# A change to a kernel

A Trainium2 kernel in raw Bass. Each change is traced through the code before it is run; then its result is given, and at the end why.

## The inputs

The reference program's inputs, by name, type and shape:

~~~text
dense_ctx: float32 [2048, 16]
ids: int32 [2048, 32]
tbl_0: float32 [125000, 32]
tbl_1: float32 [1000, 32]
tbl_2: float32 [1000, 32]
tbl_3: float32 [12500, 32]
tbl_4: float32 [1000, 32]
tbl_5: float32 [1000, 32]
tbl_6: float32 [1250, 32]
tbl_7: float32 [1250, 32]
tbl_8: float32 [1250, 32]
tbl_9: float32 [125000, 32]
tbl_10: float32 [12500, 32]
tbl_11: float32 [125000, 32]
tbl_12: float32 [12500, 32]
tbl_13: float32 [12500, 32]
tbl_14: float32 [1250, 32]
tbl_15: float32 [1250, 32]
tbl_16: float32 [1000, 32]
tbl_17: float32 [125000, 32]
tbl_18: float32 [125000, 32]
tbl_19: float32 [12500, 32]
tbl_20: float32 [1250, 32]
tbl_21: float32 [1250, 32]
tbl_22: float32 [1000, 32]
tbl_23: float32 [1250, 32]
tbl_24: float32 [125000, 32]
tbl_25: float32 [125000, 32]
tbl_26: float32 [12500, 32]
tbl_27: float32 [1250, 32]
tbl_28: float32 [1000, 32]
tbl_29: float32 [1250, 32]
tbl_30: float32 [1000, 32]
tbl_31: float32 [1000, 32]
W_top1: float32 [145, 512]
b_top1: float32 [512]
W_top2: float32 [512, 256]
b_top2: float32 [256]
W_top3: float32 [256, 1]
L0_rec_W0: float32 [128, 1024]
L0_rec_b0: float32 [128]
L0_rec_W1: float32 [128, 2048]
L0_rec_b1: float32 [128]
L0_rec_W2: float32 [1, 2048]
L0_rec_b2: float32 [1]
~~~

## The kernel

This version passes the check below. Parts that the changes do not touch are left out, as marked.

~~~python
import concourse.bass as bass
from concourse import mybir
from contextlib import ExitStack
def build(nc, dense_ctx, ids, tables, W_top1, b_top1, W_top2, b_top2, W_top3,
          W0, b0, W1, b1, W2, b2, out):
    f32 = mybir.dt.float32
    f32r = mybir.dt.float32r
    i32 = mybir.dt.int32
    ALU = mybir.AluOpType
    ACT = mybir.ActivationFunctionType
    AX = mybir.AxisListType
    BATCH, F = ids.shape
    D = tables[0].shape[1]
    ND = dense_ctx.shape[1]
    O = W0.shape[0]
    H = O // 2
    P = 128
    NBLK = BATCH // P
    DS = 8
    SPB = D // DS
    NSUP = NBLK * SPB
# ... lines 22 to 49 stand in the diff
            return ctx.enter_context(nc.sbuf_tensor(name, shape, dt))
        def ps(name, shape):
            return ctx.enter_context(nc.psum_tensor(name, shape, f32))
        def sem(name):
            return ctx.enter_context(nc.semaphore(name))
        ids_all = sb("ids_all", [P, NBLK * F], i32)
# ... lines 56 to 77 stand in the diff
        zs = sb("zs", [P, BATCH])
        zsx = sb("zsx", [64, BATCH])
        NPL, NCU = KIND.count(PLAIN), KIND.count(CUT)
# ... lines 81 to 87 stand in the diff
        wt3 = sb("wt3", [P, M2])
        b0c = sb("b0c", [P, 1])
        b1c = sb("b1c", [P, 1])
        b2c = sb("b2c", [4, 1])
        bt1 = sb("bt1", [P, M1])
# ... lines 93 to 99 stand in the diff
        w0p = stage[:, F * F + 2 * H * F:F * F + 2 * H * F + N0 * P]
        h1 = stage[:, 0:M1 * HW].rearrange("p (m c) -> p m c", m=M1)
        h2 = stage[:, M1 * HW:(M1 + M2) * HW].rearrange("p (m c) -> p m c", m=M2)
        y = stage[0:1, (M1 + M2) * HW:(M1 + M2) * HW + BATCH]
        Z0 = ps("Z0", [P, W])
        Z1 = ps("Z1", [P, W])
        TP = ps("TP", [P, 2 * HW])
        G = ps("G", [P, HW])
        S = ps("S", [P, HW])
        ids_in = sem("ids_in")
        w_in = sem("w_in")
        small_in = sem("small_in")
        const_ready = sem("const_ready")
# ... lines 113 to 122 stand in the diff
        t_done = sem("t_done")
        t_evac = sem("t_evac")
        dense_ready = sem("dense_ready")
        plain_done = sem("plain_done")
        raw_done = sem("raw_done")
        high_done = sem("high_done")
        low_done = sem("low_done")
# ... lines 130 to 136 stand in the diff
        zs_low = sem("zs_low")
        zs_high = sem("zs_high")
        g_done = sem("g_done")
        v_done = sem("v_done")
        s_done = sem("s_done")
        r_ready = sem("r_ready")
        r_free = sem("r_free")
        zs_ready = sem("zs_ready")
        top1_done = sem("top1_done")
# ... lines 146 to 151 left out
        def count(kind, n, s, last, p):
            return n * (SPB * KIND.count(kind)) + fixed(kind, s, last, p)
        def fixed(kind, s, last, p):
            l0 = KIND[N1:].count(kind)
            return 2 * l0 + s * KIND.count(kind) + KIND[:p].count(kind) \
                - (l0 if last and s == SPB - 1 else 0)
        def window(s, last, into):
            yield from ((s, p) for p in range(into, STEP if more(s, last) else N1))
            if not (last and s == SPB - 1):
                yield from ((s + 1, p) for p in range(into))
        def more(s, last):
            return not (last and s + 2 >= SPB)
        block = ctx.enter_context(nc.Block())
        @block.sync
        def _(sp):
            sp.dma_start(ids_all[:, :].rearrange("p (n f) -> p n f", f=F),
                         ids.rearrange("(n p) f -> p n f", p=P)).then_inc(ids_in, 16)
            sp.dma_start(w0s, W0).then_inc(w_in, 16)
            sp.dma_start(w1s[0:H, :], W1[H:O, :]).then_inc(w_in, 16)
            sp.dma_start(w1s[H:O, :], W1[0:H, :]).then_inc(w_in, 16)
            loads = [
                (dense_all[:, :].rearrange("p (n f) -> p n f", f=ND),
                 dense_ctx.rearrange("(n p) f -> p n f", p=P)),
                (b0c[:, :], b0.rearrange("(p a) -> p a", a=1)),
# ... lines 176 to 182 stand in the diff
                (wt3[:, :], W_top3.rearrange("(k p) a -> p (k a)", p=P)),
                (bt1[:, :], b_top1.rearrange("(k p) -> p k", p=P)),
                (bt2[:, :], b_top2.rearrange("(k p) -> p k", p=P)),
            ]
# ... lines 187 to 208 stand in the diff
            def held():
                pool.sem_inc(pool_held, 1)
            def gather(m, fields):
                held()
                for f in fields:
                    nc.gpsimd.indirect_dma_start(
                        e_gather[:, f * D:(f + 1) * D], None, tables[f],
# ... lines 216 to 221 stand in the diff
            gather(0, range(F))
            nc.gpsimd.memset(ident[:, :], 0.0).then_inc(pool_step, 1)
            pool.wait_ge(pool_step, 2)
            nc.gpsimd.affine_select(out=ident[:, :], in_=ident[:, :], compare_op=ALU.not_equal,
                                    fill=1.0, base=0, pattern=[[-1, P]], channel_multiplier=1)\
                .then_inc(const_ready, 1)
            nc.gpsimd.memset(zsx[:, :], 0.0).then_inc(const_ready, 1)
            nc.gpsimd.memset(sel4[:, :], 0.0).then_inc(pool_step, 1)
# ... lines 230 to 260 stand in the diff
            def add_direct(rows, count, slot, m, s):
                dst, src = zs[rows, bass.ds(m * P, P)], dsum[rows, slot, :]
                held()
                if s == 0:
                    nc.gpsimd.tensor_copy(dst, src).then_inc(count, 1)
                else:
                    nc.gpsimd.tensor_tensor(dst, dst, src, ALU.add).then_inc(count, 1)
                pool.wait_ge(count, m * SPB + (s + 1))
            def add_both(n, s, last):
                pool.wait_ge(summed, n * SPB + (s + 3))
                add_direct(lo, zs_low, s % 2, n, s)
                if more(s, last):
                    add_direct(hi, zs_high, s % 2, n + (s + 2) // SPB, (s + 2) % SPB)
            def add_layer2(n, s):
                rows = slice(32, 36)
                pool.wait_ge(r_ready, n * SPB + (s + 1))
                if s == 0:
                    held()
                    nc.gpsimd.tensor_copy(acc2[rows, :], r2[rows, :]).then_inc(r_free, 1)
                else:
                    nc.gpsimd.tensor_tensor(acc2[rows, :], acc2[rows, :], r2[rows, :], ALU.add)\
                        .then_inc(r_free, 1)
                pool.wait_ge(r_free, n * SPB + (1 + s + 1))
                if s == SPB - 1:
                    held()
# ... lines 286 to 299 stand in the diff
                        gather(n + 2, SPREAD[s])
                    add_both(n, s, last)
                    add_layer2(n, s)
                return at
            for g in range(2):
                pool.wait_ge(summed, g + 1)
                add_direct(hi, zs_high, g, 0, g)
            with pool.Fori(0, NBLK - 2) as n:
                one_block(n, n * BLOCK + BEGUN, True, True, False)
            at = one_block(NBLK - 2, (NBLK - 2) * BLOCK + BEGUN, True, False, False)
            one_block(NBLK - 1, at, False, False, True)
        @block.scalar
# ... lines 312 to 337 stand in the diff
                nc.scalar.activation(direct[H:O, :], Z0[H:O, :], ACT.Relu,
                                     bias=b0c[H:O, :]).then_inc(d0_ready, 1)
            def high_part(n_before, fix):
                act.wait_ge(raw_done, n_before + (fix + 1))
                act.wait_ge(used[CUT], n_before + (fix + 1))
                nc.scalar.activation(high[:, fix % RING[CUT], :], raw[:, fix % NRAW, :], ACT.Copy)\
                    .then_inc(high_done, 1)
            def high_parts(n, last, tiles):
                for s, p in tiles:
                    if KIND[p] == CUT:
# ... lines 348 to 359 stand in the diff
                evac_z0(g, g, (g + 1) * l0[KIND[-1]], 1 if g else None)
            high_parts(0, False, [(0, p) for p in range(HI_IN)])
            def one_block(n, last):
                for s in range(SPB):
                    g = n * SPB + s
                    tiles = list(window(s, last, HI_IN))
                    lead = HI_IN - PE_IN
                    for p in range(PE_IN, N1):
# ... lines 368 to 377 stand in the diff
                                count(KIND[N1 - 1], n, s, last, N1) + RING[KIND[N1 - 1]])
# ... lines 379 to 386 stand in the diff
                                n * SPB + (s + 2))
                        tiles = tiles[-lead:]
                    high_parts(n, last, tiles)
                    act.wait_ge(s_done, g + 1)
                    act.wait_ge(r_free, g + 1)
                    nc.scalar.activation(r2[32:36, :], S[0:4, 0:QW], ACT.Relu,
                                         bias=b2c[:, :]).then_inc(r_ready, 1)
            with act.Fori(0, NBLK - 1) as n:
                one_block(n, False)
            one_block(NBLK - 1, True)
            with act.Fori(0, BATCH // HW) as c:
                for m in range(M1):
                    act.wait_ge(top1_done, c * M1 + (m + 1))
                    src = (Z0, Z1)[m // 2][:, m % 2 * HW:(m % 2 + 1) * HW]
                    nc.scalar.activation(h1[:, m, :], src, ACT.Relu, bias=bt1[:, m:m + 1])\
                        .then_inc(h1_ready, 1)
                for m in range(M2):
                    act.wait_ge(top2_done, c * M2 + (m + 1))
                    nc.scalar.activation(h2[:, m, :], TP[:, m * HW:(m + 1) * HW], ACT.Relu,
                                         bias=bt2[:, m:m + 1]).then_inc(h2_ready, 1)
                act.wait_ge(top3_done, c + 1)
                nc.scalar.activation(y[:, bass.ds(c * HW, HW)], G[0:1, :], ACT.Copy).then_inc(y_ready, 1)
# ... lines 409 to 483 stand in the diff
                        .then_inc(plain_done, 1)
                    low_part()
                else:
# ... lines 487 to 498 stand in the diff
                                        AX.X, ALU.add).then_inc(summed, 1)
            def tiles_of(n, last, tiles):
# ... lines 501 to 516 stand in the diff
            low_part()
            def one_block(n, last):
                for s in range(SPB):
                    tiles_of(n, last, window(s, last, DVE_IN))
                    low_part()
                    dve.wait_ge(g_done, n * SPB + (s + 1))
                    nc.vector.tensor_tensor(v2[:, :], G[:, 0:QW], xq[:, s, :], ALU.mult)\
                        .then_inc(v_done, 1)
                    dve.wait_ge(d1_ready, n * SPB + (s + 1))
                    if more(s, last):
                        dve.wait_ge(d0_ready, n * SPB + (s + 3))
                        dve.wait_ge(zs_high, n * SPB + (s + 1))
                        sum_direct(slice(0, O), s % 2)
                    else:
                        dve.wait_ge(zs_low, n * SPB + (s - 1))
                        sum_direct(slice(0, H), s % 2)
            with dve.Fori(0, NBLK - 1) as n:
                one_block(n, False)
            one_block(NBLK - 1, True)
        @block.tensor
# ... lines 537 to 544 stand in the diff
            last.then_inc(w_turned, 1)
            for t in range(N1):
                bank = (Z1, TP)[t // 8]
                last = nc.tensor.transpose(bank[:, t % 8 * O:(t % 8 + 1) * O], w1p[:, t * P:(t + 1) * P],
# ... lines 549 to 570 stand in the diff
                kind = KIND[p]
                w = KIND[:p].count(kind)
# ... lines 573 to 578 stand in the diff
                    if done is not None:
                        pe.wait_ge(done, n_before + (fix + 1))
                    for b in range(2):
                        cols = slice(b * HW, (b + 1) * HW)
                        last = nc.tensor.matmul(Z[:, cols], wt[:, w, :], features[:, slot, cols],
# ... lines 584 to 596 stand in the diff
                for t in range(N0):
                    kind = KIND[N1 + t]
# ... lines 599 to 608 stand in the diff
                    pe.wait_ge(z1h_ready, n * SPB + (s + 1))
                if p == N1:
                    pe.wait_ge(d0_ready, n * SPB + (s + 2))
                tile(n * (SPB * KIND.count(KIND[p])), fixed(KIND[p], s, last, p), p)
            for p in range(PE_IN):
                tile_of(0, 0, False, p)
            def one_block(n, last):
                for s in range(SPB):
                    after = (s, N1 + 1) if more(s, last) else (s + 1, 1)
                    for here, p in window(s, last, PE_IN):
                        tile_of(n, here, last, p)
# ... lines 620 to 626 stand in the diff
                    if last and s == SPB - 1:
                        layer2_products(n, s)
                    pe.wait_ge(v_done, n * SPB + (s + 1))
                    nc.tensor.matmul(S[0:4, 0:QW], sel4[:, :], v2[:, :], start=True, stop=True)\
                        .then_inc(s_done, 1)
            with pe.Fori(0, NBLK - 1) as n:
                one_block(n, False)
            one_block(NBLK - 1, True)
            pe.wait_ge(zs_ready, NBLK)
            pe.wait_ge(zs_low, NSUP)
            pe.wait_ge(zs_high, NSUP)
            pe.wait_ge(dense_ready, NBLK)
            pe.wait_ge(z1h_ready, NSUP + 1)
            with pe.Fori(0, BATCH // HW) as c:
                for m in range(M1):
                    dst = (Z0, Z1)[m // 2][:, m % 2 * HW:(m % 2 + 1) * HW]
                    nc.tensor.matmul(dst, wt1a[:, m * P:(m + 1) * P], zs[:, bass.ds(c * HW, HW)],
                                     start=True, stop=False)
                    nc.tensor.matmul(dst, wt1b[:, m * P:(m + 1) * P], zsx[:, bass.ds(c * HW, HW)],
                                     start=False, stop=True).then_inc(top1_done, 1)
                for k in range(M1):
                    pe.wait_ge(h1_ready, c * M1 + (k + 1))
                    for m in range(M2):
                        last = nc.tensor.matmul(TP[:, m * HW:(m + 1) * HW], wt2[:, k, m * P:(m + 1) * P],
# ... lines 651 to 653 left out
                for k in range(M2):
                    pe.wait_ge(h2_ready, c * M2 + (k + 1))
                    last = nc.tensor.matmul(G[0:1, :], wt3[:, k:k + 1], h2[:, k, :],
                                            start=(k == 0), stop=(k == M2 - 1))
                last.then_inc(top3_done, 1)
_INS = (["dense_ctx", "ids"] + [f"tbl_{f}" for f in range(32)]
        + ["W_top1", "b_top1", "W_top2", "b_top2", "W_top3"]
        + [f"L0_rec_{w}" for w in ("W0", "b0", "W1", "b1", "W2", "b2")])
def kernel(**inputs):
# ... lines 663 to 668 left out
    for name in _INS:
        a = _np.ascontiguousarray(inputs[name])
        arrays[f"in_{name}"] = a
        aps[name] = nc.dram_tensor(f"in_{name}", a.shape, _mybir.dt.from_np(a.dtype), kind="ExternalInput").ap()
    batch = inputs["ids"].shape[0]
    out = nc.dram_tensor("out_y", (batch, 1), _mybir.dt.float32, kind="ExternalOutput").ap()
# ... lines 675 to 678 left out
~~~

## The check

Each version is built for the chip and then run in the instruction-level simulator with its race detector on. The run must end, and the outputs must be finite and agree with the reference within bounds. A version can fail by a data race, a semaphore race, a deadlock, NaN or inf, wrong values, a read of memory that it has not written, or a refusal by the build. The simulator fills memory that was never written with NaN and refuses most reads of bytes that still belong to an earlier tile. The race detector takes semaphore waits and drains, with what follows from them, as order. Queue order serves between TensorE's matmuls and transposes, except in the row-tile case below; on another engine it does not order a compute instruction's write after an earlier compute instruction's read, whatever the distance. It also counts as data races, when nothing orders them, two engines on one PSUM bank and 32-partition quadrant, reads included; two matmuls from different row tiles of one tiling mode into one bank and quadrant; and two Pool instructions in which different Q7 cores both read or both write the same 16 partitions, the cores being counted from each operand's start partition. A wait on an engine's compute instruction covers its earlier compute instructions. Most reads of SBUF or PSUM bytes last written under another tensor's name are refused, padding included.

## Change 1, to the kernel above

~~~diff
--- before.py
+++ after.py
@@ -22,28 +22,43 @@
     W = DS * P
     HW = W // 2
     QW = W // 4
-    NA, NC, NBJ = F // 8, F // 16, H // 16
+    OFF = (0, 0, F // 2, F // 2)
+    FAR = (3, 7, 11, 15)
+    NX, NH = 4, 4
+    TURN = 4
     T1, T2 = W_top1.shape[1], W_top2.shape[1]
     M1, M2 = T1 // P, T2 // P
-    ARR = [("v", 0, 1), ("v", 2, 3), ("u", 1, 3), ("v", 1, 3)] + [("u", i, i) for i in range(NA)]
-    NS = len(ARR) - NA
-    L0 = [(2, 3), (NS, 0), (NS, 1), (NS + 1, 1), (NS + 2, 1)]
-    L1 = [(i, j) for i in range(NA) for j in range(NBJ)]
+    L1 = [(i, t) for i in range(NX) for t in range(NH)]
+    L0 = [0, None, 1, 2, 3]
     N0, N1 = len(L0), len(L1)
     STEP = N1 + N0
     PLAIN, CUT = 0, 1
-    KIND = [CUT if p % 2 else PLAIN for p in range(N1)] + [PLAIN, PLAIN, CUT, PLAIN, PLAIN]
+    CUTS = (1, 4, 7, 10, 13)
+    FOLD = N1 + L0.index(None)
+    KIND = [CUT if p in CUTS or p == FOLD else PLAIN for p in range(STEP)]
     RING = [3, 3]
     NRAW = 2
     assert all(SPB * KIND.count(k) % RING[k] == 0 for k in (PLAIN, CUT))
     assert SPB * KIND.count(CUT) % NRAW == 0
-    GRP = 1 + 2 * len(ARR) + 1
-    assert GRP % 2 == 0
+    GRP = 2
     PE_IN, DVE_IN, HI_IN = 5, 7, 7
-    AFTER = {PE_IN: [0]} | {PE_IN + 1 + i: [1 + 2 * i, 2 + 2 * i] for i in range(len(ARR))}
-    AFTER[max(AFTER) + 1] = [GRP - 1]
-    assert max(AFTER) < N1
-    ROT = 2 * (NBJ - 1)
+    AFTER = {PE_IN: [0], PE_IN + 1: [1]}
+    def runs(n, f):
+        start = 0
+        for p in range(1, n + 1):
+            if p == n or any(b != a + 1 for a, b in zip(f(p - 1), f(p))):
+                yield start, p - start
+                start = p
+    def x_row(i, p):
+        b, r = divmod(p, 32)
+        return (r + OFF[b] + (FAR[b] if i is None else i)) % F
+    def PIECES(t):
+        k = TURN * t
+        return [(0, k, P - 16), (P - 16, P - 16 + k, 16 - k), (P - k, 0, k)]
+    NPIECES = 3 * (NH - 1)
+    NARR = 1 + 3 + sum(1 for i in L0 if i is not None for b in range(4) for _ in
+                       runs(32, lambda r: (x_row(i, 32 * b + r), x_row(None, 32 * b + r)))) \
+        + sum(1 for i, t in L1 for _ in runs(P, lambda p: (x_row(i, p), (p + TURN * t) % H)))
     ctx = ExitStack()
     with ctx:
         def sb(name, shape, dt=f32):
@@ -56,22 +71,20 @@
         ids_cur = sb("ids_cur", [P, F], i32)
         dense_all = sb("dense_all", [P, NBLK * ND])
         e_gather = sb("e_gather", [P, F * D])
-        e_work = sb("e_work", [P, 2 * F * D], f32r)
+        e_work = sb("e_work", [P, D, P])
         dense_work = sb("dense_work", [P, ND])
-        x2 = sb("x2", [P, HW], f32r)
-        sel = sb("sel", [P, len(ARR), P], f32r)
-        sel_q = sb("sel_q", [P, 2, P], f32r)
-        xs = sb("xs", [P, NS, W])
-        xa = sb("xa", [P, 2, NA, W])
+        xs = sb("xs", [P, 2, NX, W])
+        y_arr = sb("y_arr", [P, W])
+        xm = sb("xm", [P, W])
         xq = sb("xq", [P, 4, QW])
-        hb = sb("hb", [P, 2, NBJ, W])
+        hs = sb("hs", [P, 2, NH, W])
         plain = sb("plain", [P, RING[PLAIN], W])
         raw = sb("raw", [P, NRAW, W])
         high = sb("high", [P, RING[CUT], W], f32r)
         low = sb("low", [P, RING[CUT], W], f32r)
         direct = sb("direct", [P, W])
         dsum = sb("dsum", [P, 2, P])
-        z1h = sb("z1h", [P, W])
+        z1h = sb("z1h", [P, HW])
         v2 = sb("v2", [P, QW])
         r2 = sb("r2", [P, QW])
         acc2 = sb("acc2", [P, QW])
@@ -81,7 +94,7 @@
         w_plain = sb("w_plain", [P, NPL, O])
         w_high = sb("w_high", [P, NCU, O], f32r)
         w_low = sb("w_low", [P, NCU, O], f32r)
-        w2t = sb("w2t", [P, F])
+        w2q = sb("w2q", [P, 2, P])
         wt1a = sb("wt1a", [P, T1])
         wt1b = sb("wt1b", [64, T1])
         wt2 = sb("wt2", [P, M1, T2])
@@ -93,7 +106,7 @@
         bt2 = sb("bt2", [P, M2])
         ident = sb("ident", [P, P])
         sel4 = sb("sel4", [P, 4])
-        stage = hb[:, :, :, :].rearrange("p a b c -> p (a b c)")
+        stage = hs[:, :, :, :].rearrange("p a b c -> p (a b c)")
         w0s = stage[:, 0:F * F]
         w1s = stage[:, F * F:F * F + H * F]
         w1p = stage[:, F * F + H * F:F * F + 2 * H * F]
@@ -113,10 +126,9 @@
         pool_step = sem("pool_step")
         gathered = sem("gathered")
         pool_held = sem("pool_held")
-        pe_held = sem("pe_held")
+        sp_held = sem("sp_held")
         e_ready = sem("e_ready")
         w_arranged = sem("w_arranged")
-        sel_ready = sem("sel_ready")
         w_turned = sem("w_turned")
         w_cut = sem("w_cut")
         w_ready = sem("w_ready")
@@ -130,7 +142,9 @@
         used = [sem("plain_used"), sem("cut_used")]
         h_ready = sem("h_ready")
         d0_ready = sem("d0_ready")
-        b_rot = [sem("b_rot0"), sem("b_rot1")]
+        y_in = sem("y_in")
+        x_in = [None] + [sem(f"x_in{i}") for i in range(1, NX)]
+        h_in = [sem("h_in0"), sem("h_in1")]
         z1h_ready = sem("z1h_ready")
         d1_ready = sem("d1_ready")
         summed = sem("summed")
@@ -176,7 +190,6 @@
                 (b1c[0:H, :], b1[H:O].rearrange("(p a) -> p a", a=1)),
                 (b1c[H:O, :], b1[0:H].rearrange("(p a) -> p a", a=1)),
                 (b2c[:, :], b2.rearrange("(p a) -> p a", a=1).to_broadcast([4, 1])),
-                (w2t[H:O, :], W2.rearrange("a (h m) -> (a h) m", m=F)),
                 (wt1a[0:H, :], W_top1[H:2 * H, :]),
                 (wt1a[H:O, :], W_top1[0:H, :]),
                 (wt2[:, :, :], W_top2.rearrange("(k p) n -> p k n", p=P)),
@@ -187,22 +200,66 @@
             for dst, src in loads:
                 sp.dma_start(dst, src, allow_slow_non_contiguous=dst.shape[-1] < 8)\
                     .then_inc(small_in, 16)
-            sp.wait_ge(const_ready, 1)
+            sp.wait_ge(const_ready, 2)
+            w2v = W2.rearrange("a (h m) -> (a h) m", m=F)
+            for q in range(4):
+                half, c = divmod(q, 2)
+                for at, n in runs(F, lambda r: (x_row(0, 32 * q + r),)):
+                    m = x_row(0, 32 * q + at)
+                    sp.dma_start(w2q[half * H:(half + 1) * H, c, 32 * q + at:32 * q + at + n],
+                                 w2v[:, m:m + n]).then_inc(small_in, 16)
             sp.dma_start(wt1b[0:ND, :], W_top1[2 * H + 1:2 * H + 1 + ND, :]).then_inc(small_in, 16)
             sp.dma_start(wt1b[32:36, :], W_top1[2 * H:2 * H + 1, :].to_broadcast([4, T1])).then_inc(small_in, 16)
-            with sp.Fori(0, NSUP // 2) as pair:
-                for slot in range(2):
-                    sp.wait_ge(h_ready, pair * 4 + (2 * slot + 2))
-                    for j in range(1, NBJ):
-                        sp.dma_start(hb[0:P - 16 * j, slot, j, :], hb[16 * j:P, slot, 0, :])\
-                            .then_inc(b_rot[slot], 16)
-                        sp.dma_start(hb[P - 16 * j:P, slot, j, :], hb[0:16 * j, slot, 0, :])\
-                            .then_inc(b_rot[slot], 16)
+            def wait(semaphore, value):
+                sp.wait_ge(semaphore, value)
+                sp.sem_inc(sp_held, 1)
+            def spread_x(slot, m, y_used, x_used):
+                x0 = xs[:, slot, 0, :]
+                wait(t_evac, m * GRP + GRP)
+                y_used()
+                for b in range(4):
+                    src = 64 * (b // 2) + FAR[b]
+                    sp.dma_start(y_arr[32 * b:32 * b + 32, :], x0[src:src + 32, :]).then_inc(y_in, 16)
+                for half in range(2):
+                    sp.dma_start(xm[64 * half:64 * half + 64, :], x0[64 - 64 * half:128 - 64 * half, :])\
+                        .then_inc(y_in, 16)
+                for i in range(1, NX):
+                    x_used(i)
+                    for b in range(4):
+                        src = 64 * (b // 2) + i
+                        sp.dma_start(xs[32 * b:32 * b + 32, slot, i, :], x0[src:src + 32, :])\
+                            .then_inc(x_in[i], 16)
+            def spread_h(slot, m):
+                wait(h_ready, m * 2 + 2)
+                for t in range(1, NH):
+                    for dst, src, n in PIECES(t):
+                        sp.dma_start(hs[dst:dst + n, slot, t, :], hs[src:src + n, slot, 0, :])\
+                            .then_inc(h_in[slot], 16)
+            for m in range(2):
+                def y_used():
+                    if m:
+                        sp.wait_ge(plain_done, KIND[N1:].count(PLAIN))
+                        sp.wait_ge(raw_done, KIND[N1:].count(CUT))
+                spread_x(m, m, y_used, lambda i: None)
+                spread_h(m, m)
+            def one_block(n, last):
+                for s in range(SPB):
+                    if not more(s, last):
+                        continue
+                    def products(p):
+                        wait(plain_done, count(PLAIN, n, s, last, p))
+                        wait(raw_done, count(CUT, n, s, last, p))
+                    spread_x(s % 2, n * SPB + (s + 2), lambda: products(0),
+                             lambda i: products(NH * (i + 1)))
+                    spread_h(s % 2, n * SPB + (s + 2))
+            with sp.Fori(0, NBLK - 1) as n:
+                one_block(n, False)
+            one_block(NBLK - 1, True)
             sp.wait_ge(y_ready, BATCH // HW)
             sp.dma_start(out.rearrange("b a -> a b"), y).then_inc(y_out, 16)
             sp.wait_ge(y_out, 16)
-        NSMALL = 14 * 16
-        READY = SPB + 1
+        NSMALL = (13 + 6) * 16
+        READY = 4
         @block.gpsimd
         def _(pool):
             pool.sem_inc(r_free, 1)
@@ -216,6 +273,7 @@
                         bass.IndirectOffsetOnAxis(ids_cur[:, f:f + 1], 0)).then_inc(gathered, 16)
                 pool.wait_ge(gathered, m * (16 * F) + 16 * (fields[-1] + 1))
             nc.gpsimd.memset(wt1b[:, :], 0.0).then_inc(const_ready, 1)
+            nc.gpsimd.memset(w2q[:, :, :], 0.0).then_inc(const_ready, 1)
             pool.wait_ge(ids_in, 16)
             nc.gpsimd.tensor_copy(ids_cur[:, :], ids_all[:, 0:F]).then_inc(pool_step, 1)
             pool.wait_ge(pool_step, 1)
@@ -230,31 +288,26 @@
             pool.wait_ge(pool_step, 3)
             for q in range(4):
                 nc.gpsimd.memset(sel4[32 * q:32 * q + 32, q:q + 1], 1.0).then_inc(const_ready, 1)
-            eg = e_gather[:, :].rearrange("p (f s h e) -> p s h e f", s=SPB, h=2, e=4)
-            ew = e_work[:, :].rearrange("p (s e h t f) -> p s h e t f", s=SPB, h=2, e=4, t=2)
-            def split(m, at):
-                for sup in range(SPB):
-                    nc.gpsimd.tensor_copy(ew[:, sup, :, :, 0, :], eg[:, sup, :, :, :])\
-                        .then_inc(pool_step, 1)
-                at += SPB
-                pool.wait_ge(pool_step, at)
-                for sup in range(SPB):
-                    nc.gpsimd.tensor_tensor(ew[:, sup, :, :, 1, :], eg[:, sup, :, :, :],
-                                            ew[:, sup, :, :, 0, :].bitcast(f32), ALU.subtract)\
-                        .then_inc(e_ready, 1)
+            eg = e_gather[:, :].rearrange("p (f d) -> p d f", d=D)
+            def arrange(m):
+                for half, first, to in ((0, 0, 0), (1, F // 2, 0), (1, 0, F // 2)):
+                    n = F - first if half == 0 else F // 2
+                    dst = e_work[:, :, 64 * half:64 * half + 64].rearrange("p d (b r) -> p d b r", b=2)
+                    src = eg[:, :, first:first + n].unsqueeze(2).to_broadcast([P, D, 2, n])
+                    nc.gpsimd.tensor_copy(dst[:, :, :, to:to + n], src).then_inc(e_ready, 1)
                 nc.gpsimd.tensor_copy(dense_work[:, :], dense_all[:, bass.ds(m * ND, ND)])\
                     .then_inc(e_ready, 1)
                 pool.wait_ge(e_ready, m * READY + READY)
-                return at
             def fetch_ids(m, at):
                 nc.gpsimd.tensor_copy(ids_cur[:, :], ids_all[:, bass.ds(m * F, F)])\
                     .then_inc(pool_step, 1)
                 at += 1
                 pool.wait_ge(pool_step, at)
                 return at
-            pool.wait_ge(const_ready, 7)
+            pool.wait_ge(const_ready, 8)
             pool.wait_ge(small_in, NSMALL)
-            at = fetch_ids(1, split(0, 3))
+            arrange(0)
+            at = fetch_ids(1, 3)
             gather(1, range(F))
             BEGUN = at
             lo, hi = slice(0, H), slice(H, O)
@@ -286,14 +339,14 @@
                     nc.gpsimd.tensor_tensor(zsx[rows, bass.ds(n * P, P)], acc2[rows, 0:P],
                                             acc2[rows, P:2 * P], ALU.add).then_inc(zs_ready, 1)
                     pool.wait_ge(zs_ready, n + 1)
-            BLOCK = SPB + 1
+            BLOCK = 1
             SPREAD = {1: range(0, 8), 2: range(8, 20), 3: range(20, F)}
             def one_block(n, at, copy, fetch, last):
                 for s in range(SPB):
                     if s == 1 and copy:
                         pool.wait_ge(t_done, n * (SPB * GRP) + ((SPB - 1) * GRP + 1))
                         held()
-                        at = split(n + 1, at)
+                        arrange(n + 1)
                     if s == 1 and fetch:
                         at = fetch_ids(n + 2, at)
                     if fetch and s in SPREAD:
@@ -312,26 +365,20 @@
         def _(act):
             def evac_t(slot, q, gi, n_dense):
                 act.wait_ge(t_done, gi + (q + 1))
-                src = TP[:, q % 2 * HW:(q % 2 + 1) * HW]
-                a, second = divmod(q - 1, 2)
-                half = slice(second * HW, (second + 1) * HW)
-                if q == 0:
-                    dst = x2[:, :]
-                elif q < 1 + 2 * NS:
-                    dst = xs[:, a, half]
-                elif q < GRP - 1:
-                    dst = xa[:, slot % 2, a - NS, half]
-                else:
-                    dst = xq[:, slot % 4, :]
-                    if n_dense is not None:
-                        nc.scalar.activation(zsx[0:ND, bass.ds(n_dense * P, P)],
-                                             src[0:ND, QW:QW + P], ACT.Copy).then_inc(dense_ready, 1)
-                    src = src[:, 0:QW]
-                nc.scalar.activation(dst, src, ACT.Copy).then_inc(t_evac, 1)
+                if q == 0 and n_dense is not None:
+                    nc.scalar.activation(zsx[0:ND, bass.ds(n_dense * P, P)],
+                                         S[0:ND, QW:QW + P], ACT.Copy).then_inc(dense_ready, 1)
+                for c in range(2):
+                    rows = slice(32 * (2 * q + c), 32 * (2 * q + c) + 32)
+                    nc.scalar.activation(xq[rows, slot, :],
+                                         TP[rows, q * HW + c * QW:q * HW + (c + 1) * QW], ACT.Copy)
+                half = slice(q * HW, (q + 1) * HW)
+                nc.scalar.activation(xs[:, slot % 2, 0, half], TP[:, half], ACT.Copy)\
+                    .then_inc(t_evac, 1)
             def evac_z0(slot, g, tiles, sums):
                 act.wait_ge(used[KIND[-1]], tiles + RING[KIND[-1]])
                 for part in range(2):
-                    nc.scalar.activation(hb[part * H:(part + 1) * H, slot, 0, :], Z0[0:H, :], ACT.Relu,
+                    nc.scalar.activation(hs[part * H:(part + 1) * H, slot, 0, :], Z0[0:H, :], ACT.Relu,
                                          bias=b0c[0:H, :]).then_inc(h_ready, 1)
                 if sums is not None:
                     act.wait_ge(summed, sums)
@@ -348,12 +395,10 @@
                         high_part(n * (SPB * KIND.count(CUT)), fixed(CUT, s, last, p))
             act.sem_inc(z1h_ready, 1)
             act.wait_ge(small_in, NSMALL)
-            act.wait_ge(const_ready, 7)
+            act.wait_ge(const_ready, 8)
             l0 = [KIND[N1:].count(k) for k in (PLAIN, CUT)]
             for g in range(2):
                 for q in range(GRP):
-                    if g and q == 1:
-                        act.wait_ge(plain_done, l0[PLAIN])
                     evac_t(g, q, g * GRP, 0 if g == 0 else None)
                 for c in range(l0[CUT]):
                     high_part(0, g * l0[CUT] + c)
@@ -368,10 +413,9 @@
                         if tiles and (more(s, last) or p + lead < N1):
                             high_parts(n, last, [tiles.pop(0)])
                         for q in AFTER.get(p, []) if more(s, last) else []:
-                            i, second = divmod(q - 1 - 2 * NS, 2)
-                            if 0 <= i < NA and second == 0:
+                            if q == 0:
                                 for kind, done in ((PLAIN, plain_done), (CUT, raw_done)):
-                                    act.wait_ge(done, count(kind, n, s, last, NBJ * (i + 1)))
+                                    act.wait_ge(done, count(kind, n, s, last, NH))
                             evac_t((s + 2) % 4, q, n * (SPB * GRP) + (s + 2) * GRP,
                                    n + 1 if s + 2 == SPB else None)
                     act.wait_ge(used[KIND[N1 - 1]],
@@ -379,8 +423,11 @@
                     act.wait_ge(summed, n * SPB + (s + 2))
                     nc.scalar.activation(direct[0:H, :], Z1[0:H, :], ACT.Relu,
                                          bias=b1c[0:H, :]).then_inc(d1_ready, 1)
-                    nc.scalar.activation(z1h[H:O, :], Z1[H:O, :], ACT.Relu,
-                                         bias=b1c[H:O, :]).then_inc(z1h_ready, 1)
+                    for half in range(2):
+                        last_half = nc.scalar.activation(
+                            z1h[half * H:(half + 1) * H, :], Z1[H:O, half * HW:(half + 1) * HW],
+                            ACT.Relu, bias=b1c[H:O, :])
+                    last_half.then_inc(z1h_ready, 1)
                     high_parts(n, last, tiles[:-lead] if more(s, last) else [])
                     if more(s, last):
                         evac_z0(s % 2, n * SPB + (s + 2), count(KIND[-1], n, s, last, STEP),
@@ -409,75 +456,63 @@
         @block.vector
         def _(dve):
             dve.wait_ge(w_in, 3 * 16)
-            w0v = w0s.rearrange("o (a b) -> o a b", b=F)
-            for t, (ua, va) in enumerate(L0):
-                dst = w0p[:, t * P:(t + 1) * P].rearrange("o (u h v) -> o u h v", h=2, v=8)
-                for h in range(2):
-                    a, b = 8 * ARR[ua][1 + h], 8 * ARR[va][1 + h]
-                    one = w0v[:, a:a + 8, b:b + 8]
-                    other = w0v[:, b:b + 8, a:a + 8].rearrange("o v u -> o u v")
+            narranged = 0
+            nc.vector.memset(w0p, 0.0).then_inc(w_arranged, 1)
+            dve.wait_ge(w_arranged, 1)
+            narranged += 1
+            def diagonal(w, a, b, n):
+                at = a * F + b
+                return w[:, at:at + (F + 1) * (n - 1) + 1:F + 1]
+            for t, i in enumerate(L0):
+                if i is None:
+                    pieces = [(32 * b, F // 2, 0, F // 2) for b in range(3)]
+                else:
+                    pieces = [(p, n, x_row(i, p), x_row(None, p)) for b in range(4) for p, n in
+                              ((32 * b + p, n) for p, n in
+                               runs(32, lambda r: (x_row(i, 32 * b + r), x_row(None, 32 * b + r))))]
+                for p, n, a, b in pieces:
+                    dst = w0p[:, t * P + p:t * P + p + n]
                     if a == b:
-                        nc.vector.tensor_copy(dst[:, :, h, :], one).then_inc(w_arranged, 1)
+                        nc.vector.tensor_copy(dst, diagonal(w0s, a, b, n)).then_inc(w_arranged, 1)
                     else:
-                        nc.vector.tensor_tensor(dst[:, :, h, :], one, other, ALU.add)\
-                            .then_inc(w_arranged, 1)
-            w1v = w1s.rearrange("o (h v i r k) -> o h i r k v", v=16, i=NA, r=2, k=4)
-            w1pv = w1p.rearrange("o (i j r k v) -> o j i r k v", i=NA, j=NBJ, r=2, k=4)
-            for j in range(NBJ):
-                for k in range(4):
-                    nc.vector.tensor_copy(w1pv[:, j, :, :, k, :], w1v[:, (k + j) % 4, :, :, k, :])\
+                        nc.vector.tensor_tensor(dst, diagonal(w0s, a, b, n), diagonal(w0s, b, a, n),
+                                                ALU.add).then_inc(w_arranged, 1)
+            for tile, (i, t) in enumerate(L1):
+                for p, n in runs(P, lambda p: (x_row(i, p), (p + TURN * t) % H)):
+                    nc.vector.tensor_copy(w1p[:, tile * P + p:tile * P + p + n],
+                                          diagonal(w1s, (p + TURN * t) % H, x_row(i, p), n))\
                         .then_inc(w_arranged, 1)
-            nc.vector.memset(sel_q[:, :, :].rearrange("p a b -> p (a b)").bitcast(f32), 0.0)\
-                .then_inc(sel_ready, 1)
-            dve.wait_ge(const_ready, 7)
-            dve.wait_ge(sel_ready, 1)
-            for r in range(4):
-                rows, half = slice(32 * r, 32 * r + 32), r // 2
-                square = ident[rows, rows]
-                for a, (kind, *blocks) in enumerate(ARR):
-                    dst = sel[rows, a, :].rearrange("p (u h v) -> p u h v", h=2, v=8)
-                    for h in range(2):
-                        ones = ident[rows, 32 * r + 8 * blocks[h]:32 * r + 8 * blocks[h] + 8]
-                        ones = ones.unsqueeze(2 if kind == "u" else 1).to_broadcast([32, 8, 8])
-                        nc.vector.tensor_copy(dst[:, :, h, :], ones).then_inc(sel_ready, 1)
-                for k in range(2):
-                    q = 2 * half + k
-                    nc.vector.tensor_copy(sel_q[rows, k, 32 * q:32 * q + 32], square)\
-                        .then_inc(sel_ready, 1)
             dve.wait_ge(w_turned, 2)
-            whole, parts = [], []
-            for z in (Z1, TP):
-                pairs = z[:, :].rearrange("p (t two o) -> p two t o", two=2, o=O)
-                whole.append(pairs[:, PLAIN, :, :])
-                parts.append(pairs[:, CUT, :, :])
-            for t in range(N0):
-                (whole, parts)[KIND[N1 + t]].append(
-                    Z0[:, t * O:(t + 1) * O].rearrange("p (t o) -> p t o", t=1))
-            at = 0
-            for src in whole:
-                nc.vector.tensor_copy(w_plain[:, at:at + src.shape[1], :], src).then_inc(w_ready, 1)
-                at += src.shape[1]
-            at = 0
-            for src in parts:
-                here = slice(at, at + src.shape[1])
-                nc.vector.tensor_copy(w_high[:, here, :], src).then_inc(w_cut, 1)
-                at += src.shape[1]
-            dve.wait_ge(w_cut, len(parts))
-            at = 0
-            for src in parts:
-                here = slice(at, at + src.shape[1])
-                nc.vector.tensor_tensor(w_low[:, here, :], src, w_high[:, here, :].bitcast(f32),
+            turned = [(Z1, TP)[p // 8][:, p % 8 * O:(p % 8 + 1) * O] for p in range(N1)] \
+                + [Z0[:, t * O:(t + 1) * O] for t in range(N0)]
+            at = [0, 0]
+            parts = []
+            for kind, src in zip(KIND, turned):
+                if kind == PLAIN:
+                    nc.vector.tensor_copy(w_plain[:, at[PLAIN], :], src).then_inc(w_ready, 1)
+                else:
+                    nc.vector.tensor_copy(w_high[:, at[CUT], :], src).then_inc(w_cut, 1)
+                    parts.append(src)
+                at[kind] += 1
+            dve.wait_ge(w_cut, NCU)
+            for k, src in enumerate(parts):
+                nc.vector.tensor_tensor(w_low[:, k, :], src, w_high[:, k, :].bitcast(f32),
                                         ALU.subtract).then_inc(w_ready, 1)
-                at += src.shape[1]
+            dve.wait_ge(w_ready, NPL + NCU)
+            fold = KIND[:FOLD].count(CUT)
+            nc.vector.tensor_copy(w_high[32:64, fold, :], w_low[32:64, fold, :].bitcast(f32))\
+                .then_inc(w_ready, 1)
             waiting = []
             def low_part():
-                for n_before, fix in waiting:
+                for n_before, fix, fold in waiting:
                     dve.wait_ge(high_done, n_before + (fix + 1))
-                    nc.vector.tensor_tensor(low[:, fix % RING[CUT], :], raw[:, fix % NRAW, :],
-                                            high[:, fix % RING[CUT], :].bitcast(f32), ALU.subtract)\
-                        .then_inc(low_done, 1)
+                    rows = slice(64, P) if fold else slice(0, P)
+                    part = high[rows, fix % RING[CUT], :]
+                    dst = part if fold else low[:, fix % RING[CUT], :]
+                    nc.vector.tensor_tensor(dst, raw[rows, fix % NRAW, :], part.bitcast(f32),
+                                            ALU.subtract).then_inc(low_done, 1)
                 waiting.clear()
-            def product(kind, n_before, fix, in0, in1):
+            def product(kind, n_before, fix, in0, in1, fold=False):
                 if kind == PLAIN:
                     dve.wait_ge(used[PLAIN], n_before + (fix + 1))
                     nc.vector.tensor_tensor(plain[:, fix % RING[PLAIN], :], in0, in1, ALU.mult)\
@@ -487,12 +522,15 @@
                     nc.vector.tensor_tensor(raw[:, fix % NRAW, :], in0, in1, ALU.mult)\
                         .then_inc(raw_done, 1)
                     low_part()
-                    waiting.append((n_before, fix))
-            def layer0(slot, t, n_before, fix, groups):
-                def rows(a):
-                    return xs[:, a, :] if a < NS else xa[:, slot, a - NS, :]
-                dve.wait_ge(t_evac, groups + 1 + 2 * (max(L0[t]) + 1))
-                product(KIND[N1 + t], n_before, fix, rows(L0[t][0]), rows(L0[t][1]))
+                    waiting.append((n_before, fix, fold))
+            def layer0(slot, t, n_before, fix, m):
+                i = L0[t]
+                if t == 0:
+                    dve.wait_ge(y_in, m * (16 * 6) + 16 * 6)
+                elif i is not None:
+                    dve.wait_ge(x_in[i], m * (16 * 4) + 16 * 4)
+                product(KIND[N1 + t], n_before, fix, xs[:, slot, i or 0, :],
+                        xm[:, :] if i is None else y_arr[:, :], i is None)
             def sum_direct(rows, slot):
                 nc.vector.tensor_reduce(dsum[rows, slot, :],
                                         direct[rows, :].rearrange("p (d b) -> p b d", b=P),
@@ -501,16 +539,17 @@
                 for s, p in tiles:
                     n_before, fix = n * (SPB * KIND.count(KIND[p])), fixed(KIND[p], s, last, p)
                     if p >= N1:
-                        layer0(s % 2, p - N1, n_before, fix, n * (SPB * GRP) + (s + 2) * GRP)
+                        layer0(s % 2, p - N1, n_before, fix, n * SPB + (s + 2))
                         continue
                     if p == 0:
-                        dve.wait_ge(b_rot[s % 2], n * (16 * ROT * SPB // 2) + 16 * ROT * (s // 2 + 1))
-                    i, j = L1[p]
-                    product(KIND[p], n_before, fix, xa[:, s % 2, i, :], hb[:, s % 2, j, :])
+                        per = 16 * NPIECES
+                        dve.wait_ge(h_in[s % 2], n * (per * SPB // 2) + per * (s // 2 + 1))
+                    i, t = L1[p]
+                    product(KIND[p], n_before, fix, xs[:, s % 2, i, :], hs[:, s % 2, t, :])
             for g in range(2):
                 for t in range(N0):
                     kind = KIND[N1 + t]
-                    layer0(g, t, 0, g * KIND[N1:].count(kind) + KIND[N1:N1 + t].count(kind), g * GRP)
+                    layer0(g, t, 0, g * KIND[N1:].count(kind) + KIND[N1:N1 + t].count(kind), g)
                 dve.wait_ge(d0_ready, g + 1)
                 sum_direct(slice(H, O), g)
             tiles_of(0, False, [(0, p) for p in range(DVE_IN)])
@@ -537,8 +576,8 @@
         def _(pe):
             for kind in (PLAIN, CUT):
                 pe.sem_inc(used[kind], RING[kind])
-            pe.wait_ge(const_ready, 7)
-            pe.wait_ge(w_arranged, 2 * N0 + 4 * NBJ)
+            pe.wait_ge(const_ready, 8)
+            pe.wait_ge(w_arranged, NARR)
             for t in range(N0):
                 last = nc.tensor.transpose(Z0[:, t * O:(t + 1) * O], w0p[:, t * P:(t + 1) * P],
                                            ident[:, :])
@@ -549,22 +588,11 @@
                                            ident[:, :])
             last.then_inc(w_turned, 1)
             def turn(s, q):
-                bank = TP[:, q % 2 * HW:(q % 2 + 1) * HW]
-                if q == 0:
-                    for e in range(4):
-                        cols = slice((s * 4 + e) * P, (s * 4 + e + 1) * P)
-                        last = nc.tensor.transpose(bank[:, e * P:(e + 1) * P],
-                                                   e_work[:, cols].bitcast(f32), ident[:, :])
-                elif q < GRP - 1:
-                    k, half = divmod(q - 1, 2)
-                    rows = slice(64 * half, 64 * half + 64)
-                    last = nc.tensor.matmul(bank, sel[rows, k, :], x2[rows, :], start=True, stop=True)
-                else:
-                    if s == 0:
-                        nc.tensor.transpose(bank[0:ND, QW:QW + P], dense_work[:, :], ident[:, :])
-                    for k in range(2):
-                        last = nc.tensor.matmul(bank[:, 0:QW], sel_q[:, k, :], x2[:, k * QW:(k + 1) * QW],
-                                                start=(k == 0), stop=(k == 1))
+                if s == 0 and q == 0:
+                    nc.tensor.transpose(S[0:ND, QW:QW + P], dense_work[:, :], ident[:, :])
+                for e in range(4):
+                    last = nc.tensor.transpose(TP[:, q * HW + e * P:q * HW + (e + 1) * P],
+                                               e_work[:, DS * s + 4 * q + e, :], ident[:, :])
                 last.then_inc(t_done, 1)
             def tile(n_before, fix, p):
                 Z, first, end = (Z1, 0, N1) if p < N1 else (Z0, N1, STEP)
@@ -573,6 +601,8 @@
                 slot = fix % RING[kind]
                 if kind == PLAIN:
                     passes = [(w_plain, plain, plain_done)]
+                elif p == FOLD:
+                    passes = [(w_high, high, low_done)]
                 else:
                     passes = [(w_high, high, high_done), (w_low, high, None), (w_high, low, low_done)]
                 for k, (wt, features, done) in enumerate(passes):
@@ -584,13 +614,12 @@
                                                 start=(p == first and k == 0),
                                                 stop=(p == end - 1 and k == len(passes) - 1))
                 last.then_inc(used[kind], 1)
-            pe.wait_ge(w_ready, 2 + 2 + N0)
-            pe.wait_ge(sel_ready, 1 + 4 * (2 * len(ARR) + 2))
+            pe.wait_ge(w_ready, NPL + NCU + 1)
             pe.wait_ge(e_ready, READY)
             for g in range(2):
                 for q in range(GRP):
-                    if g * GRP + q:
-                        pe.wait_ge(t_evac, g * GRP + max(q - 1, 1 if q else 0))
+                    if g:
+                        pe.wait_ge(t_evac, q + 1)
                     turn(g, q)
                 if g:
                     pe.wait_ge(d0_ready, g)
@@ -599,10 +628,9 @@
                     tile(0, g * KIND[N1:].count(kind) + KIND[N1:N1 + t].count(kind), N1 + t)
             def layer2_products(n, s):
                 pe.wait_ge(z1h_ready, n * SPB + (s + 2))
-                pe.sem_inc(pe_held, 1)
-                for q in range(4):
-                    last = nc.tensor.matmul(G[32 * q:32 * q + 32, 0:QW], w2t[H:O, :],
-                                            z1h[H:O, q * QW:(q + 1) * QW], start=True, stop=True)
+                for c in range(2):
+                    last = nc.tensor.matmul(G[:, 0:QW], w2q[:, c, :], z1h[:, c * QW:(c + 1) * QW],
+                                            start=(c == 0), stop=(c == 1))
                 last.then_inc(g_done, 1)
             def tile_of(n, s, last, p):
                 if p == 0:
@@ -620,7 +648,7 @@
                         for q in AFTER.get(p, []) if here == s and more(s, last) else []:
                             if q == 0 and s + 2 == SPB:
                                 pe.wait_ge(e_ready, n * READY + 2 * READY)
-                            pe.wait_ge(t_evac, n * (SPB * GRP) + (s + 2) * GRP + (1 if q == 1 else q - 1))
+                            pe.wait_ge(t_evac, n * (SPB * GRP) + (s + 1) * GRP + (q + 1))
                             turn((s + 2) % SPB, q)
                         if (here, p) == after:
                             layer2_products(n, s)
~~~

### Trace

1. Inventory, in diff order.
- Constants: L1 becomes 16 (i,t) tiles, L0 = [0,None,1,2,3], CUT tiles are 1,4,7,10,13,17, GRP=2, AFTER={5:[0],6:[1]}.
- Buffers: `e_work`, `xs`, `y_arr`, `xm`, `hs`, `z1h` and `w2q` are new or reshaped. `x2`, `sel`, `sel_q`, `xa` and `w2t` go.
- Semaphores: `sp_held`, `y_in`, `x_in`, `h_in` come; `pe_held`, `sel_ready` and `b_rot` go.
- SP: loads `w2q`, spreads x and h by DMA.
- Pool: `arrange` replaces `split`, READY=4, const_ready 8.
- ACT: `evac_t` reads TP, and S for the dense part.
- DVE: diagonal weight copies, per-tile weight copies, folded low part.
- PE: `turn` transposes into TP and, for dense, into S; the fold tile has one pass; layer 2 takes two K=128 matmuls into G.

2. Counts. KIND holds 15 PLAIN and 6 CUT. With SPB=4, 60%3=0, 24%3=0 and 24%2=0. `const_ready`: wt1b, w2q, ident, zsx and four sel4 make 8. `w2q` DMAs: q=0,1 have one run each, q=2,3 two each, so 6; with one old load removed, 13+6 holds. NARR counts memset, 3 fold pieces and the same `runs` that DVE walks.

3. Is the x layout right? `arrange` puts field (r+16h)%32 at column 64h+32b+r, which is `x_row(0,p)`. `x0[64*(b//2)+i : +32]` gives (r+i+16h)%32. The largest start is 15, and 15+32=47 stays in the half. FAR[b]-i covers differences 0..15 and the fold covers 16. For L1, x-h is i-4t in blocks 0,1 and that plus 16 in blocks 2,3, so all 32 differences appear. The PIECES for k=4: rows 0..111 from 4, 112..123 from 116, 124..127 from 0. Values hold.

4. Fold tile: rows 0..31 carry high times high weight, 32..63 high times low weight (copied by `w_high[32:64, fold, :]`), 64..95 low times high weight, and weight rows 96..127 are zero from the memset. PE waits `low_done`; DVE waited `high_done`, so ACT's rows are ordered too. ACT refills the slot after `used[CUT]`.

5. Can DVE overwrite `raw` while its own low part from two CUT tiles back still reads? A plain tile lies between any two CUT tiles, so low(k-2) is issued before product(k-1). ACT waits `raw_done` for k-1, and DVE then waits `high_done` for k-1 before product(k). That chain covers the read.

6. SP spreads. `products(0)` covers the layer-0 readers of y_arr and xm for m=s+1. `products(8)`, `(12)`, `(16)` cover xs i=1,2,3. In the prologue m=1 waits plain_done 4 and raw_done 1. `y_in` grows by 96 per m, `x_in` by 64; the next group's DMAs start only after DVE consumed the former, so increments do not mix. `h_in` has 144 per slot use, and h_ready for the next write of a slot lies behind PE's use of those products. ACT's rewrite of xs i=0 waits count(...,4), behind products that waited y_in and every x_in, so the DMA reads have ended as well.

7. Deadlock in the prologue? SP waits t_evac 2, spreads x(0), then waits h_ready 2, which ACT raises after the layer-0 tiles of g=0. ACT then evacuates g=1 and t_evac reaches 4. No cycle.

8. TP: turn(m,q) waits `(s + 1) * GRP + (q + 1)`. For n=0, s=0, m=2, q=0 that is 3, the evacuation of m=1, q=0. For s=2, m=4, q=0 it is 7, which is m=3, q=0. The two halves are separate banks, so TP closes.

9. Dense: `nc.tensor.transpose(S[0:ND, QW:QW + P], ...)` writes the S bank, quadrant 0 included. ACT reads the same bank and quadrant in `activation(r2[32:36, :], S[0:4, 0:QW], ...)`. Columns are disjoint, but the Trainium skill's PSUM page states that collision goes by bank and quadrant. Does anything order ACT's r2 read of step 1 before the transpose of step 2?
PE, iteration 1: tiles (1,5)..(1,20), (2,0)..(2,4), wait v_done, matmul into S, `s_done`. Iteration 2: tile (2,5), wait e_ready 8, wait t_evac 7, transpose into S.
ACT, iteration 1: evacuations of m=3 (t_evac 7 and 8) near its start, then direct, z1h, high parts including (2,0..6), evac_z0, wait s_done 2, r2 read.

10. Candidate waits for that pair at n=0.
- t_evac 7: raised early in ACT iteration 1, before r2(1).
- e_ready 8: Pool's `arrange(1)` at s=1 precedes `add_layer2(n, 1)`; it covers only r2(0).
- z1h_ready: PE's latest is 3 (s=1), issued by ACT before r2(1).
- d0_ready and high_done of (2,0..4): also before r2(1).
- plain_done for (2,5): DVE's product belongs to its iteration 1, whose waits on used, h_in and earlier work never follow r2(1).
- v_done 2: DVE waits g_done, nothing from r2(1).
None closes it. The r2 read starts only after `s_done`, exactly when PE proceeds to (2,5) and the transpose. The old dense transpose wrote TP, not S.

11. Reverse pair: is ACT's dense read of S ordered before PE's S matmul of step 2? PE waits z1h_ready 4 at (2,17), and ACT issues z1h(2) after that evacuation. Closed. A plain S matmul against the previous r2 is closed by the same z1h wait; the dense transpose comes before it.

12. Layer 2: z1h halves, w2q columns and xq rows agree for q=2*half+c. `e_work` grows 8 KiB and y_arr and xm add 8 KiB, while xs plus xa shrink by 16 KiB and x2, sel and sel_q go, so space falls overall. Operands of the new copies stay within four dimensions.

13. Weighing: arithmetic, counts and spreads close. The one fault left is PE's dense transpose into S at superblock 2 of block 0, unordered with ACT's r2 read of S from superblock 1, same bank and quadrant. The missing order exists on every schedule, so the forecast is a PSUM bank race reported by the detector. No earlier refusal or hang is seen.

Verdict before the run: it fails with a data race (chance of passing: 8 in 100).

### Result

The version failed with a data race.

~~~text
RaceCondition: Single-core race (core 0)
WRITE(e_work) without proper synchronization with prior op READ(e_work) which is PE instruction #158, but this WRITE is only synchronized with PE instructions through #155.
Prior Instruction I-2782 :  PE Matmult wait:S[t_evac]>=R[PE_tmp_2779] out=[dt.float32@TP_set+512:[[1024, 128], [1, 128]]] in=[dt.float32@ident_set:[[128, 128], [1, 128]], dt.float32@e_work_set+3584:[[4096, 128], [1, 128]]] start_tensor_calc=True stop_tensor_calc=True is_transpose=True tile_size=(128, 128) tile_position=(0, 0) 
Current Instruction I-801 :  PL TensorCopy out=[dt.float32@e_work_set:[[4096, 128], [128, 32], [1, 64]]] in=[dt.float32@e_gather_set:[[1024, 128], [1, 32], [0, 2], [32, 32]]]  update:S[e_ready]++1
~~~

## Trying a fix

The message: Pool's write I-801, the first copy of `arrange`, is unordered with PE's read I-2782 of `e_work` at element 3584. 3584 / 128 = 28 = 8*3 + 4*1 + 0, so that read is the e=0 transpose of `turn(3, 1)`. Pool waits `t_done` for `(SPB - 1) * GRP + 1` = 7, which is `turn(3, 0)`. Formerly only q=0 read `e_work`; the changed `turn` reads it in q=1 too. The wait has to count SPB * GRP = 8 per block. Pool's wait is the place, since PE already signals each turn. The same slip, a wait left short by a moved operand, stands in steps 9 and 10: the dense transpose into S needs r2 of the preceding step. A wait for `r_ready` at `n * SPB + s` before it supplies that.

~~~diff
--- before.py
+++ after.py
@@ -345,5 +345,5 @@
                 for s in range(SPB):
                     if s == 1 and copy:
-                        pool.wait_ge(t_done, n * (SPB * GRP) + ((SPB - 1) * GRP + 1))
+                        pool.wait_ge(t_done, n * (SPB * GRP) + SPB * GRP)
                         held()
                         arrange(n + 1)
@@ -649,4 +649,5 @@
                             if q == 0 and s + 2 == SPB:
                                 pe.wait_ge(e_ready, n * READY + 2 * READY)
+                                pe.wait_ge(r_ready, n * SPB + s)
                             pe.wait_ge(t_evac, n * (SPB * GRP) + (s + 1) * GRP + (q + 1))
                             turn((s + 2) % SPB, q)
~~~

The `t_done` count 8 covers every transpose of the block, and PE reaches `turn(3, 1)` one tile after `turn(3, 0)` without needing Pool's step 1. At s=2, `r_ready` 2 covers ACT's read of S; that activation needs `s_done` 2, already given, and `r_free` 2 from Pool's step 0, so no cycle appears. The new risk is a deadlock through a left-out wait, or a further race that the first hid. The other buffer and count chains close on paper, so passing is likely. Chance of passing: 77 in 100.

The patched version passed the check.

The run confirms that the two waits together pass the check; the patched version was not run on a chip. The patch cures the reported race. The `r_ready` hunk was not tested alone, so its need rests on the printed lines. It gives up an overlap, in every block but the last: at step 2 PE waits for ACT's r2 of step 1.

## Why change 1 failed

A cross-engine write needs a wait that covers the last earlier read; the message shows it, and the skill's architecture page says engines run in parallel and synchronize only through semaphores. Before the change, later q read `x2`, so "+ 1" sufficed. On a chip Pool could overwrite columns that PE still reads. For S the rule goes by bank and quadrant; the dense transpose formerly wrote TP.

The trace in hindsight. The outcome, a data race, was forecast for a cause that the message does not name. The deciding place, Pool's `t_done` wait before `arrange(n + 1)`, was never tested against the code. Step 13 is false: "arithmetic, counts and spreads close" and "The one fault left"; that wait is 7 where 8 is needed.

The S bank fault of steps 9 and 10 is supported by the printed waits, so it is likely a second fault. The patched version mends both at once, and no run tested the S fault alone, so the result leaves that doubt open.

To carry over. When a change makes more steps of a group read a buffer, recompute the wait that guards its rewrite so that it covers the last reader, even where that wait line is unchanged.
